# A change to a kernel

A Trainium2 kernel in Tile for eight cores. Each change is traced through the code before it is run; then its result is given, and at the end why.

## The inputs

From the reference program:

~~~python
kernel_name = 'mk_seq_preln_d1_jaxref_r4_b9e82a'
~~~

The reference program's inputs, by name, type and shape, before any split over the cores:

~~~text
L0_attn_qz: bfloat16 [4, 1024, 256]
L0_attn_ternary_factor_u: bfloat16 [1024, 256]
L0_attn_ternary_factor_v: bfloat16 [1024, 256]
L0_ffn_wq: bfloat16 [256, 256]
L0_ffn_wk: bfloat16 [256, 256]
L0_ffn_wv: bfloat16 [256, 256]
L0_ffn_wo: bfloat16 [256, 256]
L0_ffn_w1: bfloat16 [256, 1024]
L0_ffn_w2: bfloat16 [1024, 256]
L0_ffn_w3: bfloat16 [256, 1024]
L0_ffn_attn_norm_w: bfloat16 [256]
L0_ffn_ff_norm_w: bfloat16 [256]
L0_ffn_moe_norm_w: bfloat16 [256]
L0_ffn_router_w: bfloat16 [256, 8]
L0_ffn_ew1: bfloat16 [8, 256, 256]
L0_ffn_ew2: bfloat16 [8, 256, 256]
L0_ffn_ew3: bfloat16 [8, 256, 256]
~~~

## The kernel

This version passes the check below.

~~~python
import ml_dtypes
import numpy as np
import concourse.bass as bass
from concourse import mybir
from concourse.replica_groups import get_cc_xor_peer_info
BF = mybir.dt.bfloat16
F32 = mybir.dt.float32
ACTF = mybir.ActivationFunctionType
OP = mybir.AluOpType
AX = mybir.AxisListType
EPS = 1e-5
NEG = -30000.0
SAFE = (75.0 / (0.25 * 256.0 * 1.03)) ** 2
def input_shard_spec():
    return {
        "L0_attn_qz": (("core_a", "core_b"), None, None),
        "L0_attn_ternary_factor_u": ("hbm", None),
        "L0_attn_ternary_factor_v": ("hbm", None),
    }
def _tables():
    kc = np.zeros((128, 1024), np.float32)
    qc = np.zeros((2, 128, 512), np.float32)
    for i in range(4):
        kc[32 * i + 16, :] = 1.0
        for j in range(4):
            kc[32 * i + 17 + j, 512 + 128 * j : 512 + 128 * (j + 1)] = 1.0
            qc[0, 32 * i + 17 + j, 128 * j : 128 * (j + 1)] = NEG
    mask = np.where(np.arange(128)[None, :] > np.arange(128)[:, None], NEG, 0.0)
    b16 = ml_dtypes.bfloat16
    return kc, qc.astype(b16), mask.astype(b16)
def kernel(tc, ins, outs):
    nc = tc.nc
    out = outs[0]
    x = ins["L0_attn_qz"]
    kc_np, qc_np, mask_np = _tables()
    kc_d = nc.inline_tensor(kc_np[:, 512:1024].astype(ml_dtypes.bfloat16), name="kconst")
    kb_d = nc.inline_tensor(np.ascontiguousarray(kc_np[:, 0:1]), name="kbias")
    qc_d = nc.inline_tensor(qc_np, name="qconst")
    mk_d = nc.inline_tensor(mask_np, name="cmask")
    bones_np = np.kron(np.eye(4), np.ones((32, 32))).astype(np.float32)
    bo_d = nc.inline_tensor(bones_np, name="blockones")
    id_d = nc.inline_tensor(np.eye(128, dtype=np.float32), name="identf32")
    from contextlib import ExitStack
    with ExitStack() as es:
        sb = es.enter_context(tc.sbuf_pool(name="sb", bufs=1))
        wk = es.enter_context(tc.sbuf_pool(name="wk", bufs=4))
        ps_ctx = tc.psum_pool(name="ps", bufs=1)
        ps = ps_ctx.__enter__()
        def psF():
            return ps.tile([128, 1024], F32, name="F", tag="F", bufs=3)
        def psT():
            return ps.tile([128, 8, 128], BF, name="T", tag="F", bufs=3)
        def psT_f32():
            return ps.tile([128, 512], F32, name="Tf", tag="F", bufs=3)
        def psA():
            return ps.tile([128, 512], F32, name="A", tag="A", bufs=1)
        def psB():
            return ps.tile([128, 512], F32, name="B", tag="B", bufs=1)
        half = nc.sync.partition_id() % 2
        xl = sb.tile([128, 8, 256], BF, name="xl")
        xv = x[0].rearrange("(j two p) d -> two p j d", two=2, p=128)
        uf = sb.tile([128, 4, 256], BF, name="uf")
        vf = sb.tile([128, 4, 256], BF, name="vf")
        halfa = nc.scalar.partition_id() % 2
        nc.sync.dma_start(out=xl[:, 0:4, :], in_=xv[bass.ds(half, 1)].rearrange("o p j d -> (o p) j d"))
        xd = nc.scalar.dma_start(out=xl[:, 4:8, :], in_=xv[bass.ds(1 - halfa, 1)].rearrange("o p j d -> (o p) j d"))
        nc.sync.dma_start(out=uf[:], in_=ins["L0_attn_ternary_factor_u"].rearrange("(m p) d -> p m d", p=128))
        nc.scalar.dma_start(out=vf[:], in_=ins["L0_attn_ternary_factor_v"].rearrange("(m p) d -> p m d", p=128))
        recv = sb.tile([128, 8, 256], BF, name="recv")
        gath = sb.tile([128, 7, 4, 256], BF, name="gath")
        ident = sb.tile([128, 128], BF, name="ident")
        nc.vector.memset(ident[:], 0.0)
        nc.gpsimd.affine_select(out=ident[:], in_=ident[:], pattern=[[-1, 128]], compare_op=OP.not_equal,
                                fill=1.0, base=0, channel_multiplier=1)
        tri = sb.tile([128, 128], BF, name="tri")
        nc.gpsimd.memset(tri[:], 3.0e38)
        nc.gpsimd.affine_select(out=tri[:], in_=tri[:], pattern=[[1, 128]], compare_op=OP.is_ge, fill=0.0,
                                base=0, channel_multiplier=-1)
        mhalf = sb.tile([128, 4], F32, name="mhalf")
        nc.vector.memset(mhalf[:], -0.5)
        def rsqrt(o, i, scale, n):
            nc.gpsimd.tensor_scalar(o, i, scale, EPS, OP.mult, OP.add)
            nc.gpsimd.tensor_tensor(o, o, mhalf[:, 0:n], OP.pow)
        def ln_stats(src, mv):
            st = wk.tile([128, 6], F32, name="bn")
            nc.vector.bn_stats(out=st[:], in_=src)
            nc.vector.bn_aggr(out=mv, in_=st[:])
        def busy(n, out, lhsT, rhs):
            for _ in range(n):
                nc.tensor.matmul(out, lhsT=lhsT, rhs=rhs, start=True, stop=True)
        fTt = sb.tile([128, 2, 2, 512], BF, name="fTt", tag="r12")
        fT = {"u": fTt[:, 0, :, :], "v": fTt[:, 1, :, :]}
        z = sb.tile([128, 8, 256], BF, name="z", tag="r4")
        mv1 = sb.tile([128, 8, 2], F32, name="mv1")
        rs1 = sb.tile([128, 8], F32, name="rs1")
        nm1 = sb.tile([128, 8], F32, name="nm1")
        zT = sb.tile([128, 2, 1024], BF, name="zT", tag="r5")
        table = sb.tile([128, 1], F32, name="table")
        every = {mybir.EngineType.PE, mybir.EngineType.Activation, mybir.EngineType.DVE, mybir.EngineType.Pool}
        with tc.manual_schedule(engines=every):
            nc.scalar.activation(table[:], mhalf[:, 0:1], ACTF.Sigmoid)
            Fw = psF()
            busy(38, Fw[:, 0:128], ident[:], ident[:])
            for nm, src in (("u", uf), ("v", vf)):
                tp = psT()
                for k in range(2):
                    for m in range(4):
                        nc.tensor.transpose(tp[:, 4 * k + m, :], src[:, m, k * 128 : (k + 1) * 128], ident[:])
                nc.scalar.copy(out=fT[nm], in_=tp[:].rearrange("p (k m) s -> p k (m s)", k=2))
            for hh in range(2):
                sl = slice(4 * hh, 4 * hh + 4)
                for i in range(4 * hh, 4 * hh + 4):
                    ln_stats(xl[:, i, :], mv1[:, i, :])
                rsqrt(rs1[:, sl], mv1[:, sl, 1], 1.0, 4)
            Fw = psF()
            busy(14, Fw[:, 0:128], ident[:], ident[:])
            tps = []
            for hh in range(2):
                sl = slice(4 * hh, 4 * hh + 4)
                nc.vector.scalar_tensor_tensor(out=nm1[:, sl], in0=mv1[:, sl, 0], scalar=-1.0, in1=rs1[:, sl],
                                               op0=OP.mult, op1=OP.mult)
                tp = psT()
                tps.append(tp)
                for i in range(4):
                    t = 4 * hh + i
                    if i % 2:
                        nc.scalar.activation(z[:, t, :], xl[:, t, :], ACTF.Identity, bias=nm1[:, t : t + 1],
                                             scale=rs1[:, t : t + 1])
                    else:
                        nc.vector.tensor_scalar(z[:, t, :], xl[:, t, :], mv1[:, t, 0:1], rs1[:, t : t + 1],
                                                OP.subtract, OP.mult)
                for i in range(4):
                    t = 4 * hh + i
                    for k in range(2):
                        nc.tensor.transpose(tp[:, 4 * k + i, :], z[:, t, k * 128 : (k + 1) * 128], ident[:])
            for hh in range(2):
                nc.vector.tensor_copy(zT[:, :, hh * 512 : (hh + 1) * 512],
                                      tps[hh][:].rearrange("p (k i) s -> p k (i s)", k=2))
        def late(ins_):
            tc.add_manual_dep(ins_.ins, xd.ins.name,
                              mybir.DependencyInfo(mybir.DependencyClass.Sync, mybir.DependencyReason.DATA),
                              reason="weights after the tokens")
        def wload(name, k, n, t=None):
            if t is None:
                t = sb.tile([128, k, n], BF, name="w_" + name)
            late(nc.sync.dma_start(out=t[:, :, :], in_=ins["L0_ffn_" + name].rearrange("(k p) n -> p k n", p=128)))
            return t
        wqk = sb.tile([128, 2, 2, 256], BF, name="wqk", tag="r14")
        wq_r = wload("wq", 2, 256, wqk[:, 0, :, :])
        wk_r = wload("wk", 2, 256, wqk[:, 1, :, :])
        wv = wload("wv", 2, 256)
        rw = wload("router_w", 2, 8)
        kc = sb.tile([128, 512], BF, name="kc")
        late(nc.sync.dma_start(out=kc[:], in_=kc_d[:]))
        kb = sb.tile([128, 1], F32, name="kb")
        late(nc.sync.dma_start(out=kb[:], in_=kb_d[:]))
        qc = sb.tile([128, 512], BF, name="qc")
        late(nc.sync.dma_start(out=qc[:], in_=qc_d[bass.ds(half, 1)].rearrange("o p q -> (o p) q")))
        cmask = sb.tile([128, 128], BF, name="cmask")
        late(nc.sync.dma_start(out=cmask[:], in_=mk_d[:]))
        bones = sb.tile([128, 128], F32, name="bones")
        late(nc.sync.dma_start(out=bones[:], in_=bo_d[:]))
        identf = sb.tile([128, 128], F32, name="identf")
        late(nc.sync.dma_start(out=identf[:], in_=id_d[:]))
        wop = sb.tile([128, 4, 256], BF, name="wop")
        nc.gpsimd.memset(wop[:], 0.0)
        wo_v = ins["L0_ffn_wo"].rearrange("(g i d) n -> i d g n", g=4, i=4)
        for i in range(4):
            late(nc.sync.dma_start(out=wop[32 * i : 32 * i + 16, :, :], in_=wo_v[i]))
        nw = {}
        for nm in ("attn_norm_w", "ff_norm_w", "moe_norm_w"):
            t = sb.tile([128, 256], BF, name=nm)
            late(nc.sync.dma_start(out=t[:], in_=ins["L0_ffn_" + nm][:].partition_broadcast(128)))
            nw[nm] = t
        wqp = sb.tile([128, 2, 16, 32], BF, name="wqp")
        wkp = sb.tile([128, 2, 16, 32], BF, name="wkp")
        nc.gpsimd.memset(wqp[:], 0.0)
        nc.gpsimd.memset(wkp[:], 0.0)
        nc.gpsimd.tensor_copy(wqp[:, :, :, 0:16], wq_r.rearrange("p k (h d) -> p k h d", d=16))
        nc.gpsimd.tensor_copy(wkp[:, :, :, 0:16], wk_r.rearrange("p k (h d) -> p k h d", d=16))
        cnt = [0]
        def evict(o, i):
            cnt[0] += 1
            if cnt[0] % 2:
                nc.vector.tensor_copy(o, i)
            else:
                nc.scalar.copy(out=o, in_=i)
        UT = sb.tile([128, 4, 1024], BF, name="UT", tag="r1")
        VT = sb.tile([128, 4, 1024], BF, name="VT", tag="r2")
        Ut = sb.tile([128, 4, 8, 128], BF, name="Ut", tag="r3")
        Vt = sb.tile([128, 4, 8, 128], BF, name="Vt", tag="r9")
        def proj(dst, nm, hp, eng):
            F = psF()
            for n in range(2):
                for k in range(2):
                    nc.tensor.matmul(F[:, n * 512 : (n + 1) * 512], lhsT=fT[nm][:, k, hp * 128 : (hp + 1) * 128],
                                     rhs=zT[:, k, n * 512 : (n + 1) * 512], start=(k == 0), stop=(k == 1))
            if eng == "a":
                nc.scalar.copy(out=dst[:, hp, :], in_=F[:])
            else:
                nc.vector.tensor_copy(dst[:, hp, :], F[:])
        def projN(dst, nm, hp):
            F = psF()
            for t in range(8):
                for k in range(2):
                    nc.tensor.matmul(F[:, t * 128 : (t + 1) * 128], lhsT=zT[:, k, t * 128 : (t + 1) * 128],
                                     rhs=fT[nm][:, k, hp * 128 : (hp + 1) * 128], start=(k == 0), stop=(k == 1))
            nc.vector.tensor_copy(dst[:, hp, :, :].rearrange("p t r -> p (t r)"), F[:])
        def natT(dst, src, hp):
            nc.sync.dma_start_transpose(out=dst[:, hp, :, :], in_=src[:, hp, :])
        v1T = sb.tile([128, 4, 1024], BF, name="v1T", tag="r7")
        v2T = sb.tile([128, 4, 1024], BF, name="v2T", tag="r8")
        part1 = sb.tile([128, 1024], F32, name="part1", tag="r6")
        pairs = []
        for hp in range(4):
            for ti, th in enumerate((1, 0)):
                order = (0, 2, 4, 6) if ti == 0 else (4, 6, 0, 2)
                for pos, st in enumerate(order):
                    pairs.append((hp, th, st, ti, pos))
        live, sgT, acc, quad = {}, {}, {}, {}
        DIRECT = (6, 13, 20, 27, len(pairs) - 1)
        def do_F(p, j):
            hp, th, st, ti, pos = pairs[p]
            F = psF()
            for a in range(2):
                nc.tensor.matmul(F[:, a * 512 : (a + 1) * 512],
                                 lhsT=UT[a * 64 : (a + 1) * 64, hp, (st + j) * 128 : (st + j + 1) * 128],
                                 rhs=VT[a * 64 : (a + 1) * 64, hp, th * 512 : (th + 1) * 512],
                                 start=True, stop=True)
            if j == 0:
                if p % 2 == 0:
                    quad[0] = sb.tile([128, 2, 2, 2, 512], BF, name="sg", tag="e%d" % (p // 2 % 3))
                live[p] = quad[0][:, p % 2]
            sg = live[p]
            nc.scalar.activation(sg[:, j].rearrange("p a t -> p (a t)"), F[:], ACTF.Sigmoid, scale=1.0 / 1024.0)
            if j == 1 and p not in DIRECT:
                t = wk.tile([128, 2, 2, 4, 128], BF, name="sgT", tag="sgT", bufs=5)
                nc.sync.dma_start_transpose(out=t[:].rearrange("p u a c s -> p (u a c) s"),
                                            in_=sg.rearrange("p u a t -> p (u a t)"))
                sgT[p] = lambda a, tt: t[:, :, a, tt, :]
        def do_FT(p, j):
            hp, th, st, ti, pos = pairs[p]
            F = psF()
            for c in range(2):
                tt = 2 * j + c
                for a in range(2):
                    nc.tensor.matmul(F[:, a * 512 + c * 256 : a * 512 + (c + 1) * 256],
                                     lhsT=VT[a * 64 : (a + 1) * 64, hp, (th * 4 + tt) * 128 : (th * 4 + tt + 1) * 128],
                                     rhs=UT[a * 64 : (a + 1) * 64, hp, st * 128 : (st + 2) * 128],
                                     start=True, stop=True)
            if j == 0:
                t = wk.tile([128, 2, 2, 512], BF, name="sgD", tag="sgT", bufs=5)
                sgT[p] = lambda a, tt: t[:, tt // 2, a, (tt % 2) * 256 : (tt % 2) * 256 + 256]
                sgT[p, 0] = t
            nc.scalar.activation(sgT[p, 0][:, j, :, :].rearrange("p a n -> p (a n)"), F[:], ACTF.Sigmoid,
                                 scale=1.0 / 1024.0)
        def do_v2(p):
            hp, th, st, ti, pos = pairs[p]
            if pos == 0:
                acc["v2"] = psA()
            A = acc["v2"]
            for j in range(2):
                for a in range(2):
                    nc.tensor.matmul(A[a * 64 : (a + 1) * 64, :], lhsT=Ut[:, hp, st + j, a * 64 : a * 64 + 64],
                                     rhs=live[p][:, j, a, :], start=(pos == 0 and j == 0), stop=(pos == 3 and j == 1))
            if pos == 3:
                nc.vector.tensor_copy(v2T[:, hp, th * 512 : (th + 1) * 512], A[:])
        def do_v1(p):
            hp, th, st, ti, pos = pairs[p]
            if pos % 2 == 0:
                acc["v1"] = psB()
            B = acc["v1"]
            c = (pos % 2) * 256
            for tt in range(4):
                for a in range(2):
                    nc.tensor.matmul(B[a * 64 : (a + 1) * 64, c : c + 256],
                                     lhsT=Vt[:, hp, th * 4 + tt, a * 64 : a * 64 + 64],
                                     rhs=sgT[p](a, tt), start=(tt == 0), stop=(tt == 3))
            if pos % 2:
                c0 = (st // 4) * 512
                if ti == 0:
                    nc.vector.tensor_copy(part1[:, c0 : c0 + 512], B[:])
                else:
                    nc.vector.tensor_tensor(v1T[:, hp, c0 : c0 + 512], B[:], part1[:, c0 : c0 + 512], OP.add)
        Gs = sb.tile([128, 8, 256], BF, name="Gs", tag="r10")
        xg = sb.tile([128, 8, 256], F32, name="xg", tag="r11")
        xr = xg
        x2 = sb.tile([128, 8, 256], F32, name="x2", tag="r1")
        def do_G(t0):
            G = ps.tile([128, 2, 256], F32, name="G", tag="F", bufs=3)
            for i in range(2):
                n = 0
                for src, fac in ((v1T, uf), (v2T, vf)):
                    for hp in range(4):
                        nc.tensor.matmul(G[:, i, :], lhsT=src[:, hp, (t0 + i) * 128 : (t0 + i + 1) * 128],
                                         rhs=fac[:, hp, :], start=(n == 0), stop=(n == 7))
                        n += 1
            sl = slice(t0, t0 + 2)
            nc.scalar.activation(Gs[:, sl, :], G[:], ACTF.Copy, scale=1.0 / 1024.0)
            dst, addend = (x2, xr) if t0 < 4 else (xg, xl)
            nc.vector.scalar_tensor_tensor(out=dst[:, sl, :], in0=G[:], scalar=1.0 / 1024.0, in1=addend[:, sl, :],
                                           op0=OP.mult, op1=OP.add)
        def send(src_q):
            for arm in tc.SwitchCoreId([mybir.EngineType.Pool]):
                pr = get_cc_xor_peer_info(arm.logical, 1, node_id_4=arm.node_id_4)
                cc.remote_dma(recv[:, 4 * (1 - src_q) : 4 * (1 - src_q) + 4, :], Gs[:, 4 * src_q : 4 * src_q + 4, :],
                              remote_sem=cc.sems[src_q], pid=pr.peer_pid, routing_id=pr.peer_routing_id,
                              dma_engine_mask=pr.peer_dma_mask)
        flag = sb.tile([128, 1], mybir.dt.int32, name="flag")
        gsum = sb.tile([128, 4], F32, name="gsum")
        gmx = sb.tile([128, 1], F32, name="gmx")
        def bound(st):
            if st < 2:
                for g in (2 * st, 2 * st + 1):
                    gq = psT_f32()
                    for w, wt in enumerate((wqp, wkp)):
                        for k in range(2):
                            wg = wt[:, k, 4 * g : 4 * g + 4, :].rearrange("p h d -> p (h d)")
                            nc.tensor.matmul(gq[:, w * 128 : (w + 1) * 128], lhsT=wg, rhs=wg, start=(k == 0),
                                             stop=(k == 1))
                    gm = wk.tile([128, 128], F32, name="gm", tag="gm", bufs=2)
                    nc.vector.tensor_tensor(gm[:], gq[:, 0:128], bones[:], OP.mult)
                    nc.vector.tensor_tensor(gm[:], gm[:], gq[:, 128:256], OP.mult)
                    nc.vector.tensor_reduce(gsum[:, g : g + 1], gm[:], AX.X, OP.add)
            elif st == 2:
                gq = psT_f32()
                nc.tensor.matmul(gq[:, 0:4], lhsT=bones[:], rhs=gsum[:], start=True, stop=True)
                nc.vector.tensor_reduce(gmx[:], gq[:, 0:4], AX.X, OP.max)
            else:
                gq = psT_f32()
                nc.tensor.matmul(gq[0:1, 0:128], lhsT=gmx[:], rhs=identf[:], start=True, stop=True)
                nc.vector.tensor_reduce(gmx[0:1, :], gq[0:1, 0:128], AX.X, OP.max)
                nc.vector.tensor_scalar(gmx[0:1, :], gmx[0:1, :], SAFE, None, OP.is_le)
                nc.vector.tensor_scalar(flag[0:1, :], gmx[0:1, :], -1.0, 1.0, OP.mult, OP.add)
        LAG = 4
        NP = len(pairs)
        extra = {}
        for hp in range(1, 4):
            b0 = 8 * (hp - 1)
            extra[b0 + 2] = lambda hp=hp: proj(UT, "u", hp, "v")
            extra[b0 + 3] = lambda hp=hp: proj(VT, "v", hp, "v")
            if hp == 2:
                extra[b0 + 5] = lambda hp=hp: natT(Ut, UT, hp)
            else:
                extra[b0 + 5] = lambda hp=hp: projN(Ut, "u", hp)
            extra[b0 + 6] = lambda hp=hp: natT(Vt, VT, hp)
        for st, p in enumerate((25, 26, 27, 28)):
            extra[p] = lambda st=st: bound(st)
        with tc.manual_schedule(engines={mybir.EngineType.PE, mybir.EngineType.SP}):
            proj(UT, "u", 0, "v")
            proj(VT, "v", 0, "a")
            for p in range(NP + LAG):
                if p in DIRECT:
                    do_F(p, 0)
                    do_F(p, 1)
                    do_FT(p, 0)
                    do_FT(p, 1)
                elif p < NP:
                    do_F(p, 0)
                    do_F(p, 1)
                if p == 0:
                    projN(Ut, "u", 0)
                if p == 1:
                    projN(Vt, "v", 0)
                if p in extra:
                    extra[p]()
                if p == NP - 1:
                    warm = sb.tile([128, 1], BF, name="warm")
                    nc.scalar.activation(warm[:], live[p][:, 1, 1, 511:512], ACTF.Exp)
                if 1 <= p <= NP:
                    do_v2(p - 1)
                if p >= LAG:
                    do_v1(p - LAG)
                if p == NP - 3 + LAG:
                    do_G(4)
                if p == NP - 2 + LAG:
                    do_G(6)
        ew = {}
        for n, nm in enumerate(("ew1", "ew3", "ew2")):
            t = sb.tile([128, 8, 2, 256], BF, name=nm, tag="e%d" % n)
            for e4 in range(2):
                nc.sync.dma_start(out=t[:, 4 * e4 : 4 * e4 + 4], in_=ins["L0_ffn_" + nm][4 * e4 : 4 * e4 + 4].rearrange(
                    "e (k p) n -> p e k n", p=128))
            ew[nm] = t
        w1 = wload("w1", 2, 1024)
        w3 = wload("w3", 2, 1024)
        w2 = wload("w2", 8, 256)
        cc = es.enter_context(
            tc.collective(replica_groups=[list(range(8))], shared_outs=[recv[:], gath[:]], sems=5)
        )
        unsafe = nc.values_load(flag[0:1, 0:1], engines=[mybir.EngineType.PE, mybir.EngineType.DVE],
                                min_val=0, max_val=1)
        send(1)
        cc.wait_inc(cc.sems[1], 16, acquire=[recv[:, 0:4, :]])
        z2 = sb.tile([128, 8, 256], BF, name="z2", tag="r4")
        z2f = sb.tile([128, 4, 256], F32, name="z2f", tag="r6")
        z2l = sb.tile([128, 4, 256], BF, name="z2l", tag="r13")
        mv2 = sb.tile([128, 8, 2], F32, name="mv2")
        rs2 = sb.tile([128, 8], F32, name="rs2")
        nm2 = sb.tile([128, 8], F32, name="nm2")
        xz = sb.tile([128, 4, 256], F32, name="xz", tag="r7")
        def ln2_stats(t0):
            sl = slice(t0, t0 + 2)
            for t in (t0, t0 + 1):
                ln_stats(x2[:, t, :], mv2[:, t, :])
            rsqrt(rs2[:, sl], mv2[:, sl, 1], 1.0, 2)
        def ln2_x(t0):
            sl = slice(t0, t0 + 2)
            nc.vector.tensor_tensor(x2[:, sl, :], xg[:, sl, :], recv[:, sl, :], OP.add)
        def ln2_z(t0, act):
            sl = slice(t0, t0 + 2)
            if act:
                nc.vector.scalar_tensor_tensor(out=nm2[:, sl], in0=mv2[:, sl, 0], scalar=-1.0, in1=rs2[:, sl],
                                               op0=OP.mult, op1=OP.mult)
            for t in (t0, t0 + 1):
                if act:
                    nc.scalar.activation(z2[:, t, :], x2[:, t, :], ACTF.Identity, bias=nm2[:, t : t + 1],
                                         scale=rs2[:, t : t + 1])
                else:
                    nc.vector.tensor_scalar(z2[:, t, :], x2[:, t, :], mv2[:, t, 0:1], rs2[:, t : t + 1],
                                            OP.subtract, OP.mult)
        every = {mybir.EngineType.PE, mybir.EngineType.DVE, mybir.EngineType.Activation, mybir.EngineType.Pool}
        with tc.manual_schedule(engines=every):
            for i in range(2):
                nc.vector.tensor_tensor(xr[:, 2 * i : 2 * i + 2, :], xl[:, 2 * i : 2 * i + 2, :],
                                        recv[:, 2 * i : 2 * i + 2, :], OP.add)
            do_G(0)
            ln2_stats(0)
            do_G(2)
        send(0)
        cc.wait_inc(cc.sems[0], 16, acquire=[recv[:, 4:8, :]])
        ps_ctx.__exit__(None, None, None)
        ps = es.enter_context(tc.psum_pool(name="ps2", bufs=1, reuse_waits="tile"))
        def psS():
            return ps.tile([128, 2, 512], F32, name="S", tag="S", bufs=2)
        hn = [0]
        def tagH():
            hn[0] += 1
            return "H%d" % (hn[0] % 2)
        def psH(tag=None):
            return ps.tile([128, 512], F32, name="H", tag=tag or tagH(), bufs=1)
        def psT():
            return ps.tile([128, 8, 128], BF, name="T", tag=tagH(), bufs=1)
        def psA():
            return ps.tile([128, 512], F32, name="A", tag="A", bufs=1)
        def psB():
            return ps.tile([128, 512], F32, name="B", tag="B", bufs=1)
        z2T = sb.tile([128, 2, 1024], BF, name="z2T", tag="r5")
        z2lT = sb.tile([128, 2, 512], BF, name="z2lT", tag="r14")
        KT = sb.tile([128, 4, 1024], BF, name="KT", tag="r2")
        QT = sb.tile([128, 4, 512], BF, name="QT", tag="r12")
        vp = sb.tile([128, 8, 16, 32], BF, name="vp", tag="r9")
        nc.gpsimd.memset(vp[:], 1.0)
        def ln2_T(t0, eng):
            tp = psT()
            for i in range(2):
                for k in range(2):
                    nc.tensor.transpose(tp[:, 2 * k + i, :], z2[:, t0 + i, k * 128 : (k + 1) * 128], ident[:])
            o, i_ = z2T[:, :, t0 * 128 : (t0 + 2) * 128], tp[:, 0:4, :].rearrange("p (k i) s -> p k (i s)", k=2)
            if eng:
                nc.scalar.copy(out=o, in_=i_)
            else:
                nc.vector.tensor_copy(o, i_)
        def ln2_f(t0):
            sl = slice(t0, t0 + 2)
            nc.vector.scalar_tensor_tensor(out=nm2[:, sl], in0=mv2[:, sl, 0], scalar=-1.0, in1=rs2[:, sl],
                                           op0=OP.mult, op1=OP.mult)
            for t in (t0, t0 + 1):
                nc.scalar.activation(z2f[:, t, :], x2[:, t, :], ACTF.Identity, bias=nm2[:, t : t + 1],
                                     scale=rs2[:, t : t + 1])
        def ln2_low():
            for t in range(4):
                nc.gpsimd.tensor_tensor(z2l[:, t, :], z2f[:, t, :], z2[:, t, :], OP.subtract)
            for t in range(4):
                nc.gpsimd.tensor_tensor(xz[:, t, :], x2[:, t, :], z2f[:, t, :], OP.add)
        def heads(wt, hh, g2, put):
            F = psS()
            for n in range(2):
                g = 2 * g2 + n
                for k in range(2):
                    nc.tensor.matmul(F[:, n, :], lhsT=wt[:, k, 4 * g : 4 * g + 4, :].rearrange("p h d -> p (h d)"),
                                     rhs=z2T[:, k, hh * 512 : (hh + 1) * 512], start=(k == 0), stop=(k == 1))
            put(slice(2 * g2, 2 * g2 + 2), F)
        def put_q(gs, F):
            nc.vector.tensor_tensor(QT[:, gs, :], F[:], qc[:].unsqueeze(1).to_broadcast([128, 2, 512]), OP.add)
        def put_k0(gs, F):
            nc.scalar.activation(KT[:, gs, 0:512], F[:], ACTF.Identity, bias=kb[:])
        def put_k1(gs, F):
            nc.vector.tensor_tensor(KT[:, gs, 512:1024], F[:], kc[:].unsqueeze(1).to_broadcast([128, 2, 512]), OP.add)
        def vproj(t0):
            F = psS()
            for i in range(4):
                for k in range(2):
                    nc.tensor.matmul(F[:, i // 2, (i % 2) * 256 : (i % 2) * 256 + 256],
                                     lhsT=z2T[:, k, (t0 + i) * 128 : (t0 + i + 1) * 128],
                                     rhs=wv[:, k, :], start=(k == 0), stop=(k == 1))
            nc.scalar.copy(out=vp[:, t0 : t0 + 4, :, 0:16], in_=F[:].rearrange("p b (i h d) -> p (b i) h d", i=2, d=16))
        def lowT():
            tp = psT()
            for k in range(2):
                for i in range(4):
                    nc.tensor.transpose(tp[:, 4 * k + i, :], z2l[:, i, k * 128 : (k + 1) * 128], ident[:])
            nc.vector.tensor_copy(z2lT[:], tp[:].rearrange("p (k i) s -> p k (i s)", k=2))
        gbc = sb.tile([128, 8, 512], BF, name="gbc", tag="r8")
        gateb = sb.tile([128, 4, 8], BF, name="gateb")
        def router():
            lg = psH()
            for i in range(4):
                n = 0
                for src in (z2T, z2lT):
                    for k in range(2):
                        nc.tensor.matmul(lg[:, i * 8 : (i + 1) * 8], lhsT=src[:, k, i * 128 : (i + 1) * 128], rhs=rw[:, k, :],
                                         start=(n == 0), stop=(n == 3))
                        n += 1
            lgv = lg[:, 0:32].rearrange("p (i e) -> p i e", e=8)
            lmax = sb.tile([128, 4], F32, name="lmax")
            nc.vector.tensor_reduce(lmax[:], lgv, AX.X, OP.max)
            ev = sb.tile([128, 4, 8], F32, name="ev")
            nc.vector.tensor_tensor(ev[:], lgv, lmax[:].unsqueeze(2).to_broadcast([128, 4, 8]), OP.subtract)
            nc.scalar.activation(ev[:], ev[:], ACTF.Exp)
            esum = sb.tile([128, 4], F32, name="esum")
            nc.vector.tensor_reduce(esum[:], ev[:], AX.X, OP.add)
            nc.vector.reciprocal(esum[:], esum[:])
            top = sb.tile([128, 4, 8], F32, name="top")
            rep = sb.tile([128, 4, 8], F32, name="rep")
            for i in range(4):
                nc.vector.max(out=top[:, i, :], in_=ev[:, i, :])
            nc.vector.memset(top[:, :, 2:8], -5.0)
            for i in range(4):
                nc.vector.match_replace(out=rep[:, i, :], in_to_replace=top[:, i, :], in_values=ev[:, i, :], imm_value=0.0)
            gate = sb.tile([128, 4, 8], F32, name="gate")
            nc.vector.tensor_tensor(gate[:], ev[:], rep[:], OP.subtract)
            nc.vector.tensor_tensor(gateb[:], gate[:], esum[:].unsqueeze(2).to_broadcast([128, 4, 8]), OP.mult)
        def gates():
            for q in range(4):
                gp = psS()
                for u in range(2):
                    e = 2 * q + u
                    for i in range(4):
                        nc.tensor.matmul(gp[:, u, i * 128 : (i + 1) * 128],
                                         lhsT=gateb[:, i, e : e + 1].to_broadcast([128, 128]),
                                         rhs=ident[:], start=True, stop=True)
                if q % 2:
                    nc.vector.tensor_scalar(gbc[:, 2 * q : 2 * q + 2, :], gp[:], 0.5, None, OP.mult)
                else:
                    nc.scalar.activation(gbc[:, 2 * q : 2 * q + 2, :], gp[:], ACTF.Copy, scale=0.5)
        def row_maxima():
            mx = wk.tile([128, 4, 2, 16], F32, name="mx", tag="mx", bufs=1)
            mpad = wk.tile([128, 16, 32], BF, name="mpad", tag="mpad", bufs=1)
            nc.vector.memset(mpad[:], 0.0)
            for j in range(4):
                n = (j + 1) * 128
                for h in range(16):
                    g, i = h // 4, h % 4
                    for w in range(2):
                        F = psH()
                        nc.tensor.matmul(F[:, 0:n], lhsT=QT[32 * i : 32 * i + 32, g, j * 128 : (j + 1) * 128],
                                         rhs=KT[32 * i : 32 * i + 32, g, w * 512 : w * 512 + n],
                                         start=True, stop=True, tile_position=(32 * i, 0))
                        if w == 0:
                            nc.tensor.matmul(F[:, j * 128 : n], lhsT=ident[:], rhs=cmask[:], start=False, stop=True,
                                             skip_group_check=True)
                        nc.vector.tensor_reduce(mx[:, j, w, h : h + 1], F[:, 0:n], AX.X, OP.max)
                nc.vector.tensor_tensor(mx[:, j, 0, :], mx[:, j, 0, :], mx[:, j, 1, :], OP.max)
                nc.vector.tensor_scalar(mpad[:, :, 16], mx[:, j, 0, :], -1.0, None, OP.mult)
                tp = psT()
                for g in range(4):
                    nc.tensor.transpose(tp[:, g, :], mpad[:, 4 * g : 4 * g + 4, :].rearrange("p h d -> p (h d)"), ident[:])
                nc.vector.tensor_tensor(QT[:, :, j * 128 : (j + 1) * 128], QT[:, :, j * 128 : (j + 1) * 128],
                                        tp[:, 0:4, :], OP.add)
        oT = sb.tile([128, 4, 512], BF, name="oT", tag="r10")
        pvs, Ps = {}, {}
        def att_S(st, pairwise=False):
            F = [psS() for _ in range(2)]
            rows = ((0, 1), (2, 3)) if pairwise else ((0, 1, 2, 3),)
            for w, (g, j, q0, n, off, _, _), i4 in (
                [(w, b, i4) for i4 in rows for w in range(2) for b in st]
            ):
                if True:
                    kt = 4 * w + j
                    for i in i4:
                        nc.tensor.matmul(F[i // 2][:, i % 2, w * 256 + off : w * 256 + off + n],
                                         lhsT=KT[32 * i : 32 * i + 32, g, kt * 128 : (kt + 1) * 128],
                                         rhs=QT[32 * i : 32 * i + 32, g, q0 : q0 + n],
                                         start=True, stop=True, tile_position=(32 * i, 0))
            P = wk.tile([128, 4, 2, 256], BF, name="P", tag="sgT", bufs=5)
            for i in range(2):
                nc.scalar.activation(P[:, 2 * i : 2 * i + 2, :, :].rearrange("p i w n -> p (i w n)"),
                                     F[i][:].rearrange("p i n -> p (i n)"), ACTF.Exp, scale=0.25)
            Ps[st] = P
        def att_mask(st):
            P = Ps[st]
            offs = [off for g, j, q0, n, off, _, _ in st if q0 == 128 * j]
            if len(offs) == 2:
                v = P[:, :, 0, :].rearrange("p i (o n) -> p i o n", o=2)
                nc.vector.tensor_tensor(v, v, tri[:].unsqueeze(1).unsqueeze(1).to_broadcast([128, 4, 2, 128]), OP.min)
            elif offs:
                v = P[:, :, 0, offs[0] : offs[0] + 128]
                nc.vector.tensor_tensor(v, v, tri[:].unsqueeze(1).to_broadcast([128, 4, 128]), OP.min)
        def att_PV(st):
            P = Ps.pop(st)
            for g, j, q0, n, off, acc, col in st:
                new = acc not in pvs
                if new:
                    pvs[acc] = psB() if acc == "0b" else psA()
                for w in (1, 0):
                    kt = 4 * w + j
                    for i in range(4):
                        nc.tensor.matmul(pvs[acc][32 * i : 32 * i + 32, col : col + n], lhsT=vp[:, kt, 4 * g + i, :],
                                         rhs=P[:, i, w, off : off + n], start=(new and w == 1), stop=True,
                                         tile_position=(0, 32 * i), skip_group_check=True)
        pTs = {}
        def norm_a(acc, width):
            pT = wk.tile([128, 16, 32], F32, name="pT", tag="pT", bufs=2)
            nc.vector.transpose(pT[:, 0 : width // 32, :].rearrange("p c r -> p (c r)"), pvs[acc][:, 0:width])
            pTs[acc] = pT
        def norm_b(acc, parts):
            n = parts[-1][2] + parts[-1][3]
            pT = pTs.pop(acc)[:, 0 : n // 32, :]
            rc = wk.tile([128, 16], F32, name="rc", tag="rc", bufs=2)
            nc.vector.reciprocal(rc[:, 0 : n // 32], pT[:, :, 16])
            oN = wk.tile([128, 16, 32], BF, name="oN", tag="oN", bufs=2)
            nc.vector.tensor_tensor(oN[:, 0 : n // 32, :], pT,
                                    rc[:, 0 : n // 32].unsqueeze(2).to_broadcast([128, n // 32, 32]), OP.mult)
            oNf = oN[:].rearrange("p c r -> p (c r)")
            for g, q0, c, w in parts:
                nc.vector.transpose(oT[:, g, q0 : q0 + w], oNf[:, c : c + w])
        def rms_scale(src, pre=1.0):
            junk = wk.tile([128, 256], BF, name="junk", tag="junk", bufs=2)
            ss = wk.tile([128, 1], F32, name="ss", tag="ss", bufs=4)
            nc.scalar.activation(junk[:], src, ACTF.Square, scale=pre, accum_out=ss[:])
            rs = wk.tile([128, 1], F32, name="rs", tag="rs", bufs=4)
            rsqrt(rs[:], ss[:], 1.0 / 256.0, 1)
            return rs
        def mm_glu(H, wt, rhs, nm):
            n = 512 // nm
            for m in range(nm):
                for k in range(2):
                    nc.tensor.matmul(H[:, m * n : (m + 1) * n], lhsT=wt(k, m), rhs=rhs(k), start=(k == 0), stop=(k == 1))
        def glu_a(H, wa, rhs, nm):
            mm_glu(H, wa, rhs, nm)
            n = 512 // nm
            th_ = wk.tile([128, nm, n], BF, name="th_", tag="th_", bufs=2)
            nc.scalar.activation(th_[:].rearrange("p m n -> p (m n)"), H, ACTF.Tanh, scale=0.5)
            am = wk.tile([128, nm, n], BF, name="am", tag="am", bufs=2)
            nc.vector.scalar_tensor_tensor(out=am[:], in0=th_[:], scalar=1.0,
                                           in1=H.rearrange("p (m n) -> p m n", m=nm), op0=OP.add, op1=OP.mult)
            return am
        def glu_b(H, wb, rhs, dst, nm, am):
            mm_glu(H, wb, rhs, nm)
            nc.vector.tensor_tensor(dst, am[:], H.rearrange("p (m n) -> p m n", m=nm), OP.mult)
        base = sb.tile([128, 4, 256], F32, name="base", tag="r11")
        hb = sb.tile([128, 4, 256], BF, name="hb", tag="r13")
        hT = sb.tile([128, 2, 512], BF, name="hT", tag="r14")
        fg = sb.tile([128, 8, 512], BF, name="fg", tag="r3")
        ob = sb.tile([128, 4, 256], BF, name="ob")
        ams, g2s, mos, mss = {}, {}, {}, {}
        def exp_a(hf, e):
            q0 = 256 * hf
            ams[hf, e] = glu_a(psH("H0")[:], lambda k, m: ew["ew1"][:, e, k, m * 128 : (m + 1) * 128],
                               lambda k: z2T[:, k, q0 : q0 + 256], 2)
        def exp_b(hf, e):
            q0 = 256 * hf
            gg = wk.tile([128, 2, 256], BF, name="gg", tag="gg", bufs=3)
            glu_b(psH("H1")[:], lambda k, m: ew["ew3"][:, e, k, m * 128 : (m + 1) * 128],
                  lambda k: z2T[:, k, q0 : q0 + 256], gg[:], 2, ams.pop((hf, e)))
            g2 = wk.tile([128, 2, 256], BF, name="g2", tag="g2", bufs=3)
            nc.gpsimd.tensor_tensor(g2[:], gg[:], gbc[:, e : e + 1, q0 : q0 + 256].to_broadcast([128, 2, 256]), OP.mult)
            g2s[hf, e] = g2
        def exp_O(hf, e):
            if e == 0:
                mos[0] = psB()
            mo, g2 = mos[0], g2s.pop((hf, e))
            for m in range(2):
                for i in range(2):
                    nc.tensor.matmul(mo[:, i * 256 : (i + 1) * 256], lhsT=g2[:, m, i * 128 : (i + 1) * 128],
                                     rhs=ew["ew2"][:, e, m, :], start=(e == 0 and m == 0 and i == 0),
                                     stop=(e == 7 and m == 1), skip_group_check=True)
        def moe_copy(hf):
            ms = wk.tile([128, 2, 256], F32, name="ms", tag="ms", bufs=1)
            nc.vector.tensor_copy(ms[:].rearrange("p i n -> p (i n)"), mos[0][:])
            mss[hf] = ms
        def moe_ss(hf):
            mss[hf, "rs"] = [rms_scale(mss[hf][:, i, :]) for i in range(2)]
        def moe_out(hf):
            for i in range(2):
                t = 2 * hf + i
                nc.vector.scalar_tensor_tensor(out=base[:, t, :], in0=mss[hf][:, i, :], scalar=mss[hf, "rs"][i][:],
                                               in1=nw["moe_norm_w"][:], op0=OP.mult, op1=OP.mult)
                nc.gpsimd.tensor_tensor(base[:, t, :], base[:, t, :], xz[:, t, :], OP.add)
        def dense_a(t):
            ao = psH()[:, 0:256]
            for g in range(4):
                nc.tensor.matmul(ao, lhsT=oT[:, g, t * 128 : (t + 1) * 128], rhs=wop[:, g, :],
                                 start=(g == 0), stop=(g == 3))
            rs = rms_scale(ao)
            tm = wk.tile([128, 256], F32, name="tm", tag="tm", bufs=2)
            nc.vector.tensor_tensor(tm[:], ao, nw["attn_norm_w"][:], OP.mult)
            nc.vector.scalar_tensor_tensor(out=hb[:, t, :], in0=tm[:], scalar=rs[:], in1=z2f[:, t, :],
                                           op0=OP.mult, op1=OP.add)
            nc.vector.scalar_tensor_tensor(out=base[:, t, :], in0=tm[:], scalar=rs[:], in1=base[:, t, :],
                                           op0=OP.mult, op1=OP.add)
        def dense_t(t):
            tp = psT()
            for k in range(2):
                nc.tensor.transpose(tp[:, k, :], hb[:, t, k * 128 : (k + 1) * 128], ident[:])
            nc.vector.tensor_copy(hT[:, :, t * 128 : (t + 1) * 128], tp[:, 0:2, :])
        def dense_h(t, u, wide=False):
            c0 = 4 * u * 128
            H = psS() if wide else None
            H = (H[:, 0, :], H[:, 1, :]) if wide else (psH("H0")[:], psH("H1")[:])
            am = glu_a(H[0], lambda k, m: w1[:, k, c0 + m * 128 : c0 + (m + 1) * 128],
                       lambda k: hT[:, k, t * 128 : (t + 1) * 128], 4)
            glu_b(H[1], lambda k, m: w3[:, k, c0 + m * 128 : c0 + (m + 1) * 128],
                  lambda k: hT[:, k, t * 128 : (t + 1) * 128], fg[:, 4 * u : 4 * u + 4, t * 128 : (t + 1) * 128], 4, am)
        def dense_o(t):
            fo = psH()[:, 0:256]
            for m in range(8):
                nc.tensor.matmul(fo, lhsT=fg[:, m, t * 128 : (t + 1) * 128], rhs=w2[:, m, :],
                                 start=(m == 0), stop=(m == 7))
            rs = rms_scale(fo, 0.5)
            tm = wk.tile([128, 256], F32, name="tm", tag="tm", bufs=2)
            nc.vector.tensor_tensor(tm[:], fo, ffh[:], OP.mult)
            nc.vector.scalar_tensor_tensor(out=ob[:, t, :], in0=tm[:], scalar=rs[:], in1=base[:, t, :],
                                           op0=OP.mult, op1=OP.add)
        ffh = sb.tile([128, 256], F32, name="ffh")
        nc.gpsimd.tensor_scalar(ffh[:], nw["ff_norm_w"][:], 0.5, None, OP.mult)
        ov = out.rearrange("b (j two p) d -> b two p j d", two=2, p=128)
        def gather(hf, a, b, q):
            sl = slice(2 * hf + a, 2 * hf + b)
            sem = cc.sems[2 + q]
            for arm in tc.SwitchCoreId([mybir.EngineType.Pool]):
                r = arm.logical % 8
                if r:
                    pr = get_cc_xor_peer_info(arm.logical, r, node_id_4=arm.node_id_4)
                    cc.remote_dma(gath[:, r - 1, sl, :], ob[:, sl, :], remote_sem=sem, pid=pr.peer_pid,
                                  routing_id=pr.peer_routing_id, dma_engine_mask=pr.peer_dma_mask)
                else:
                    n = sum(get_cc_xor_peer_info(arm.logical, q, node_id_4=arm.node_id_4).peer_dma_mask.bit_count()
                            for q in range(1, 8))
                    cc.wait_inc(sem, n, acquire=[gath[:, :, sl, :]])
        ex = [(hf, e) for hf in (1, 0) for e in range(8)]
        every = {mybir.EngineType.PE, mybir.EngineType.DVE, mybir.EngineType.Activation, mybir.EngineType.Pool}
        with tc.manual_schedule(engines=every):
            Fw = psS()
            busy(14, Fw[:, 0, :], ident[:], wv[:].rearrange("p k n -> p (k n)"))
            ln2_z(0, False)
            ln2_T(0, True)
            ln2_f(0)
            ln2_stats(2)
            ln2_x(4)
            ln2_z(2, False)
            ln2_T(2, True)
            ln2_f(2)
            ln2_stats(4)
            ln2_x(6)
            ln2_stats(6)
            ln2_low()
            ln2_z(4, True)
            heads(wqp, 0, 0, put_q)
            heads(wkp, 0, 0, put_k0)
            ln2_z(6, True)
            heads(wqp, 0, 1, put_q)
            heads(wkp, 0, 1, put_k0)
            lowT()
            ln2_T(4, False)
            ln2_T(6, False)
            vproj(0)
            router()
            heads(wkp, 1, 0, put_k1)
            heads(wkp, 1, 1, put_k1)
            vproj(4)
            gates()
        with tc.If(unsafe):
            row_maxima()
        steps, ends = [], {}
        for gp in range(2):
            for u in range(2):
                for j in range(3):
                    steps.append(((2 * gp + u, j, 256, 256, 0, "3%d" % gp, 256 * u),))
            steps.append(tuple((2 * gp + u, 3, 384, 128, 128 * u, "3%d" % gp, 256 * u + 128) for u in range(2)))
            ends[len(steps) - 1] = ("3%d" % gp, 512, [(2 * gp + u, 256, 256 * u, 256) for u in range(2)])
        for g in range(4):
            steps.append(tuple((g, j, 128, 128, 128 * j, "1", 128 * g) for j in range(2)))
        ends[len(steps) - 1] = ("1", 512, [(g, 128, 128 * g, 128) for g in range(4)])
        for gp in range(2):
            acc = "0" + "ab"[gp]
            steps.append(tuple((2 * gp + u, 0, 0, 128, 128 * u, acc, 128 * u) for u in range(2)))
            ends[len(steps) - 1] = (acc, 256, [(2 * gp + u, 0, 128 * u, 128) for u in range(2)])
        NS = len(steps)
        mid = {n: [] for n in range(NS + 1)}
        post = {n: [] for n in range(NS + 1)}
        for u in range(16):
            mid[u + 2].append(lambda u=u: exp_O(*ex[u]))
        for hf, u in ((1, 7), (0, 15)):
            post[u + 2].append(lambda hf=hf: moe_copy(hf))
            post[u + 3].append(lambda hf=hf: moe_ss(hf))
            post[u + 4].append(lambda hf=hf: moe_out(hf))
        mid[16] += [lambda: dense_a(2), lambda: dense_a(3)]
        mid[17] += [lambda: dense_t(2), lambda: dense_t(3), lambda: dense_h(2, 0)]
        mid[18] += [lambda: dense_h(2, 1), lambda: dense_h(3, 0)]
        mid[19] += [lambda: dense_h(3, 1), lambda: dense_o(2)]
        pe = {mybir.EngineType.PE}
        nb = [None]
        def att(rng):
            for n in rng:
                if n < 16:
                    exp_a(*ex[n])
                if nb[0]:
                    norm_b(nb[0][0], nb[0][2])
                    nb[0] = None
                if n < NS:
                    att_S(steps[n], n >= 16)
                for f in mid[n]:
                    f()
                if n:
                    att_PV(steps[n - 1])
                if n < 16:
                    exp_b(*ex[n])
                if n - 1 in ends:
                    nb[0] = ends[n - 1]
                    norm_a(nb[0][0], nb[0][1])
                if n < NS:
                    att_mask(steps[n])
                for f in post[n]:
                    f()
        att(range(NS + 1))
        if True:
            norm_b(nb[0][0], nb[0][2])
            dense_a(1)
            dense_o(3)
            dense_a(0)
            dense_t(1)
            dense_h(1, 0)
        gather(1, 0, 2, 0)
        if True:
            dense_h(1, 1, True)
            dense_t(0)
            dense_h(0, 0)
            dense_h(0, 1, True)
            dense_o(1)
        gather(0, 1, 2, 1)
        if True:
            dense_o(0)
        gather(0, 0, 1, 2)
        is0 = nc.sync.partition_id() == 0
        with tc.If(is0):
            for sl in (slice(2, 4), slice(1, 2), slice(0, 1)):
                nc.sync.dma_start(out=ov[0, 0][:, sl, :], in_=ob[:, sl, :])
                for r in range(1, 8):
                    nc.sync.dma_start(out=ov[r // 2, r % 2][:, sl, :], in_=gath[:, r - 1, sl, :])
~~~

## The check

Each version is built for the chip and then run in the instruction-level simulator with its race detector on. The run must end, and the outputs must be finite and agree with the reference within bounds. A version can fail by a data race, a semaphore race, a deadlock, NaN or inf, wrong values, a read of memory that it has not written, or a refusal by the build. The simulator fills memory that was never written with NaN and refuses most reads of bytes that still belong to an earlier tile. Tile gives a tile its slot at its first write; tiles of one tag take their slots in the order in which the code first writes them, while other ready work may be reordered; a deadlock over slots is found when the kernel is built. The race detector takes semaphore waits and drains, with what follows from them, as order. Queue order serves between TensorE's matmuls and transposes, except in the row-tile case below; on another engine it does not order a compute instruction's write after an earlier compute instruction's read, whatever the distance. It also counts as data races, when nothing orders them, two engines on one PSUM bank and 32-partition quadrant, reads included; two matmuls from different row tiles of one tiling mode into one bank and quadrant; and two Pool instructions in which different Q7 cores both read or both write the same 16 partitions, the cores being counted from each operand's start partition. A wait on an engine's compute instruction covers its earlier compute instructions. Most reads of SBUF or PSUM bytes last written under another tensor's name are refused, padding included.

## Change 1, to the kernel above

~~~diff
--- before.py
+++ after.py
@@ -468,9 +468,10 @@
             for t in (t0, t0 + 1):
                 nc.scalar.activation(z2f[:, t, :], x2[:, t, :], ACTF.Identity, bias=nm2[:, t : t + 1],
                                      scale=rs2[:, t : t + 1])
-        def ln2_low():
-            for t in range(4):
+        def ln2_low(t0):
+            for t in (t0, t0 + 1):
                 nc.gpsimd.tensor_tensor(z2l[:, t, :], z2f[:, t, :], z2[:, t, :], OP.subtract)
+        def ln2_xz():
             for t in range(4):
                 nc.gpsimd.tensor_tensor(xz[:, t, :], x2[:, t, :], z2f[:, t, :], OP.add)
         def heads(wt, hh, g2, put):
@@ -752,10 +753,12 @@
             ln2_z(2, False)
             ln2_T(2, True)
             ln2_f(2)
+            ln2_low(0)
             ln2_stats(4)
             ln2_x(6)
+            ln2_low(2)
             ln2_stats(6)
-            ln2_low()
+            ln2_xz()
             ln2_z(4, True)
             heads(wqp, 0, 0, put_q)
             heads(wkp, 0, 0, put_k0)
@@ -766,11 +769,10 @@
             ln2_T(4, False)
             ln2_T(6, False)
             vproj(0)
+            vproj(4)
             router()
             heads(wkp, 1, 0, put_k1)
             heads(wkp, 1, 1, put_k1)
-            vproj(4)
-            gates()
         with tc.If(unsafe):
             row_maxima()
         steps, ends = [], {}
@@ -824,6 +826,7 @@
                     att_mask(steps[n])
                 for f in post[n]:
                     f()
+        gates()
         att(range(NS + 1))
         if True:
             norm_b(nb[0][0], nb[0][2])
~~~

### Trace

1. Hunks in order.
 - `ln2_low` gains a `t0` argument and covers two t. It writes z2l (tag r13) from z2f and z2 on Pool. The xz loop becomes `ln2_xz` (xz tag r7, reads x2 and z2f).
 - The call list has `ln2_low(0)` after `ln2_f(2)`, `ln2_low(2)` after `ln2_x(6)`, and `ln2_xz()` after `ln2_stats(6)`.
 - `vproj(4)` moves before `router()`. It touches PSUM tag S, z2T columns 512:1024 and vp[4:8].
 - `gates()` leaves the manually scheduled block and now follows `tc.If(unsafe)`, just before `att(...)`. It touches four tag S tiles, gateb, ident and gbc (tag r8).

2. Coverage of the split. `ln2_low(0)` does t=0,1 and `ln2_low(2)` does t=2,3, so z2l[:, 0..3, :] is fully written, as lowT reads it (`z2l[:, i, ...]`, i in 0..3). xz still runs `range(4)`. The old call `ln2_low()` without an argument is gone.

3. Does `ln2_low(0)` read z2f or z2 before they are written? z2[0,1] comes from `ln2_z(0, False)` on DVE, and z2f[0,1] from `ln2_f(0)` on ScalarE. Both are called earlier. For t=2,3, `ln2_z(2, False)` and `ln2_f(2)` stand before `ln2_low(2)`. Tile derives the cross-engine waits from these accesses.

4. Can the fixed queue orders form a cycle? Pool now runs rsqrt(2), low(0), rsqrt(4), low(2), rsqrt(6), xz.
 - low(0) waits on ScalarE's `ln2_f(0)`, which waits on nm2 from DVE. DVE needs only rs2[0:2], from the earlier block's rsqrt.
 - low(2) waits on `ln2_f(2)`. ScalarE before it has the z2T copy of `ln2_T(2, True)`, which needs the transposes of z2[2,3]; DVE makes these from rs2[2:4], given by rsqrt(2), ahead of low(0).
 - DVE's nm2 for `ln2_z(4, True)` needs rsqrt(4), which is behind low(0) only, and nothing low(0) needs lies after that DVE instruction. No cycle appears.

5. Pool cores: z2l, z2f, z2, xz, x2 and rs2 operands all start at partition 0 and span 128 partitions. Core k therefore stays on 16k..16k+15 in each, and the different-core hazard that the Trainium skill's GPSIMD page warns of does not arise.

6. Slots: z2l is the first holder of r13; hb comes only in dense_a. xz replaces v1T in r7, whose last reader is `do_G(2)` in the previous block, traced before. xz's first write comes later than that in either version.

7. `vproj(4)`: lhsT is z2T[:, k, 512:1024], written by `ln2_T(4, False)` and `ln2_T(6, False)`, both above it. vp was set by `nc.gpsimd.memset(vp[:], 1.0)`. The tag S sequence is busy, four heads, vproj(0), vproj(4), two put_k1 heads. PE's k1 heads need the vproj slots freed by ScalarE copies; on ScalarE these precede the router Exp, so they wait for no router result. router takes a psH tile, and vproj takes none, so the `hn` parity that `tagH` returns is unchanged.

8. `gates()` after the If: is gateb still valid? Its only writer is the last line of router, before the If; row_maxima does not touch gateb or gbc. row_maxima writes QT, mx and mpad, with PSUM H0/H1. KT and QT are not used by gates. The If needs flag registers only on PE and DVE, and gates stays outside it.

9. Does any reader of gbc precede it? The sole reader is exp_b, `gbc[:, e : e + 1, q0 : q0 + 256]`, called in `att`, after gates. gates q=0..3 fills planes 0..7; ex[0] = (1,0) reads plane 0, ex[7] = (1,7) reads plane 7, ex[15] = (0,7) likewise. r8's former holder v2T had its last read in `do_G(2)`.

10. Could free reordering deadlock tag S? Tag order is four gates tiles, then att_S pairs, with two slots. Gates tile 0 needs only gateb and ident, and is evicted by ScalarE; tile 1 by DVE; tiles 2 and 3 follow the same way, then steps[0] takes its two. exp_a may run first on H0, and exp_b holds H1 only until its DVE product into gg. The Pool product that waits for gbc holds gg, not PSUM. With gg at three, even a stalled Pool leaves gates free to finish.

11. PSUM conflicts: each gp bank has four start=True writes on disjoint columns, each complete by itself, so a bit clear loses nothing. The eviction reads the whole tile after all eight, ordered by Tile's semaphores. S 4 banks, H0, H1, A, B make eight, unchanged.

12. Values: the arithmetic is identical, only its order changes. The riskiest new access is exp_b's Pool read of gbc against the now freely scheduled gates; it is closed by `gates()` standing before `att(range(NS + 1))`, which gives a tracked dependency. The forecast is a pass; the remaining doubt is the builder's schedule around the If.

Verdict before the run: it passes the check (chance of passing: 90 in 100).

### Result

The version passed the check.

## Why change 1 passed

A near version read memory that it had not written, or went out of bounds:

~~~text
concourse.bass_interp.WorkerFailure: Worker process crashed during simulation: 1 (exit code 1), 2 (exit code 1), 3 (exit code 1), 4 (exit code 1), 5 (exit code 1), 6 (exit code 1), 7 (exit code 1), 8 (exit code 1)
Worker 1 raised RuntimeError: Attempt to read data for sbuf tensor gbc_2478 (id: 130) accessed memory that's potentially conflicting with
- v2T_311 (line 212, id: 49)
(The other workers' errors are in this exception's `raised`, and on stderr.)
~~~

From that version to this one:

~~~diff
--- before.py
+++ after.py
@@ -827,7 +827,6 @@
                 for f in post[n]:
                     f()
-        att(range(1))
         gates()
-        att(range(1, NS + 1))
+        att(range(NS + 1))
         if True:
             norm_b(nb[0][0], nb[0][2])
~~~

The fragile point is the first use of gbc. Its only writer is `gates()`. Its only reader is the Pool product in exp_b, `gbc[:, e : e + 1, q0 : q0 + 256]`. In this version `gates()` stands directly before `att(range(NS + 1))`, so planes 0 to 7 are written in code order before the first trip. Tile then tracks a read after a write and supplies the wait.

The near version ran `att(range(1))` first. At n=0 that calls `exp_a(*ex[0])`, `att_S(steps[0], ...)` and `exp_b(*ex[0])`. With ex[0] = (1, 0) and q0 = 256, exp_b reads gbc[:, 0:1, 256:512] before gates has written anything. A dependency tracker has no earlier write to wait on there.

gbc has tag r8, shared with v2T. The message says a read of gbc_2478 met memory of v2T_311, so the bytes still belonged to v2T. The message does not print the reading instruction, but exp_b is the only reader of gbc in the code, and n=0 is its only trip ahead of `gates()` in the near version. The rule, a refused read of an earlier tile's bytes, comes from the check and the message. Moving the whole `att` call below `gates()` removes that read.

The trace in hindsight. Step 9 decided it, with step 12 naming the same access: gbc's sole reader follows `gates()`, and v2T is the former holder of r8. The near version's message shows exactly that hazard. Recounted: the Pool order in step 4, the S sequence in step 7, planes 0 to 7 in step 9, and 4 + 4 = 8 banks in step 11 all agree with the code. The pass settles, for this build and simulation, the doubt in step 12 about the schedule around the If and the slot question in step 10. It settles nothing about a chip run.

To carry over. When a producer of a whole tile is moved later among calls that consume it, find the first trip that reads the tile and check that the producer stands before it in code order, above all where the tile's tag was held by another tile.
